# A change to a kernel

A Trainium2 kernel in raw Bass. Each change is traced through the code before it is run; then its result is given, and at the end why.

## The inputs

The reference program's inputs, by name, type and shape:

~~~text
x: float32 [1, 2048, 256]
ctx_1024: float32 [1, 1601, 256]
mask_1x1xSxS2_ik0: int32 [1, 1, 2048, 1601]
L0_attn_Wq: float32 [256, 256]
L0_attn_Wk: float32 [256, 256]
L0_attn_Wv: float32 [256, 256]
L0_attn_q_gamma: float32 [16]
L0_attn_q_beta: float32 [16]
L0_attn_k_gamma: float32 [16]
L0_attn_k_beta: float32 [16]
L0_attn_Wo: float32 [256, 256]
L0_attn_bo: float32 [256]
L0_xattn_Wq: float32 [256, 256]
L0_xattn_bq: float32 [256]
L0_xattn_Wk: float32 [256, 256]
L0_xattn_bk: float32 [256]
L0_xattn_Wv: float32 [256, 256]
L0_xattn_bv: float32 [256]
L0_xattn_Wo: float32 [256, 256]
L0_xattn_bo: float32 [256]
L0_ffn_weight: float32 [256, 256]
L0_ffn_bias: float32 [256]
L1_attn_w_attn: float32 [768, 256]
L1_attn_b_attn: float32 [768]
L1_attn_w_proj: float32 [256, 256]
L1_attn_b_proj: float32 [256]
L1_attn_w_fc: float32 [1024, 256]
L1_attn_b_fc: float32 [1024]
L1_attn_w_mlp_proj: float32 [256, 1024]
L1_attn_b_mlp_proj: float32 [256]
L1_xattn_q_w: float32 [256, 256]
L1_xattn_q_b: float32 [256]
L1_xattn_k_w: float32 [256, 256]
L1_xattn_k_b: float32 [256]
L1_xattn_v_w: float32 [256, 256]
L1_xattn_v_b: float32 [256]
L1_xattn_o_w: float32 [256, 256]
L1_xattn_o_b: float32 [256]
L1_ffn_gate_w: float32 [8, 256]
L1_ffn_gate_bias: float32 [8]
L1_ffn_w1: float32 [8, 512, 256]
L1_ffn_w2: float32 [8, 256, 512]
L1_ffn_w3: float32 [8, 512, 256]
L1_ffn_sw1: float32 [512, 256]
L1_ffn_sw2: float32 [256, 512]
L1_ffn_sw3: float32 [512, 256]
~~~

## The kernel

This version passes the check below. Parts that the changes do not touch are left out, as marked.

~~~python
from contextlib import ExitStack, contextmanager
import numpy as np
import concourse.bass as bass
from concourse import mybir
F32 = mybir.dt.float32
BF16 = mybir.dt.bfloat16
F32R = mybir.dt.float32r
I32 = mybir.dt.int32
I16 = mybir.dt.int16
FP8 = mybir.dt.float8e4
ALU = mybir.AluOpType
ACT = mybir.ActivationFunctionType
AX = mybir.AxisListType.X
RMAX = bass.bass_isa.ReduceOp.max
P = 128
S = 2048
S2 = 1601
D = 256
H = 16
HD = D // H
NT = S // P
NT2 = -(-S2 // P)
NC = D // P
CH = 512
HALF = S // 2
KQ = HD * 6
KM = KQ + 3
Q_SCALE = HD ** -0.5
FF = 4 * D
NE = 9
INTER = 512
# ... lines 32 to 38 stand in the diff
@contextmanager
def phase(nc):
    number = nc.next_id()
    turns = PHASES_SO_FAR[id(nc)] = PHASES_SO_FAR.get(id(nc), 0) + 1
    first = FIRST_SEMAPHORE + PHASE_SEMAPHORES * (turns % 2)
    sems = []
    def sem(name):
        assert len(sems) < PHASE_SEMAPHORES
        sems.append(nc.alloc_semaphore(name=f"{name}_{number}", num=first + len(sems)))
        return sems[-1]
# ... lines 49 to 52 left out
class Chain:
    def __init__(self, eng, sem, start=0):
        self.eng, self.sem, self.n = eng, sem, start
    def link(self, ins):
        self.n += 1
        ins.then_inc(self.sem, 1)
        self.eng.wait_ge(self.sem, self.n)
def load_phase(nc, e):
    with phase(nc) as sem:
        loaded = sem("loaded")
        with nc.Block() as block:
            @block.sync
            def _(sp):
# ... lines 66 to 68 left out
                for dst, src in pairs:
                    sp.dma_start(dst, src).then_inc(loaded, 16)
# ... lines 71 to 80 left out
def attention_phase(nc, e, keys, causal, masked, loads, query, key, value, ahead, projection, normed, eps, kept=None,
                    masks_ahead=False, select=False, later=(), prefetch=()):
# ... lines 83 to 86 left out
        for half in range(2):
# ... lines 88 to 90 left out
    ns = len(slots)
# ... lines 92 to 95 left out
    nu = len(units)
    pieces_max = max(u[1] for u in units) + 1
    M_BANKS, S_FIRST, O_BANK, P_SLOTS = 3, 3, 7, 4
# ... lines 99 to 112 left out
    before = {n: share[ring[i - 1]] if i else 0 for i, n in enumerate(ring)}
    early_units = share[ns - 1]
    with ExitStack() as held, phase(nc) as sem:
        number = nc.next_id()
        slots_memory = held.enter_context(nc.sbuf_tensor(f"parts_{number}", [P, SLOTS * 5 * CH // 2], F32))[:, :]
# ... lines 118 to 123 left out
        unit_ready, unit_used, parts_set = sem("unit_ready"), sem("unit_used"), sem("parts_set")
        s_ready, exp_done, pv_done = sem("s_ready"), sem("exp_done"), sem("pv_done")
        front_made, v_kept, v_shifted, o_copied = sem("front_made"), sem("v_kept"), sem("v_shifted"), sem("o_copied")
        loaded, high, rest_made, middle, low = (sem(n) for n in ("loaded", "high", "rest_made", "middle", "low"))
        stored = [sem(f"stored{i}") for i in range(SLOTS)]
        o_out = [sem(f"o_out{i}") for i in range(2)]
        later_in, pads_set = sem("later_in"), sem("pads_set")
        sums_in, rec_made, rec_out, scaled = sem("sums_in"), sem("rec_made"), sem("rec_out"), sem("scaled")
# ... lines 132 to 138 stand in the diff
        O_PS = e.ps[:, O_BANK, :]
        heads_out = [slots_memory[:, c * S:(c + 1) * S] for c in range(NC)]
# ... lines 141 to 157 stand in the diff
            return e.ps[:, first:first + 2, :].rearrange("p a b -> p (a b)")
        def front_bank(item):
            return e.ps[:, S_FIRST + place[item] % FRONT, :]
        def store(eng, i):
            job, dst, o, a, n = work[i]
            eng.wait_ge(high, i + 1)
            eng.wait_ge(middle, i + 1)
            eng.wait_ge(low, i + 1)
            eng.dma_start(dst[8 * o:8 * o + 8, :, :, a:a + n].rearrange("h d s t -> (h d) s t"),
                          parts[:, i % SLOTS, :, 0:n]).then_inc(stored[i % SLOTS], 16)
        def stored_until(eng, count):
            for j in range(SLOTS):
# ... lines 170 to 175 stand in the diff
                def load(h):
                    b = h % 3
                    if keys % P and h < 3:
                        sp.wait_ge(pads_set, b + 1)
                    if h >= 3:
                        sp.wait_ge(s_ready, (h - 2) * ns)
                    row = 0
                    for n in (3, 2, 1):
                        for i in range(n):
                            sp.dma_start(ks[b][row:row + HD, 0:keys], e.kd[h, :, 3 - n, 0:keys]).then_inc(stack_in[b], 16)
                            sp.dma_start(qs[b][row:row + HD, :], e.qd[h, :, i, :]).then_inc(stack_in[b], 16)
# ... lines 187 to 193 left out
                        sp.dma_start(e.md[2 * i:2 * i + 2].rearrange("s t (b c) -> b (s t) c", b=4),
                                     e.mturn[:, 32 * i:32 * i + 32]).then_inc(max_out, 16)
                    sp.wait_ge(max_out, 32 * (h + 1))
                    sp.dma_start(qs[b][KQ:KM, :], e.md[0:3].rearrange("s t c -> s (t c)")).then_inc(max_in, 16)
# ... lines 198 to 224 stand in the diff
                    sp.dma_start(dst, src).then_inc(ahead_in, 16)
                for i in range(0, len(work), 2):
                    store(sp, i)
                    if i == n_first + 2:
                        stored_until(sp, n_first)
# ... lines 230 to 242 stand in the diff
                        for dst, src in later[2 * h - 4:2 * h - 2]:
                            sp.dma_start(dst, src).then_inc(later_in, 16)
                    if h == 9:
# ... lines 246 to 259 stand in the diff
                if masks_ahead:
                    sp.wait_ge(mask_chain, NT + 2 * NT2)
                for dst, src in prefetch:
                    sp.dma_start(dst, src).then_inc(fetched, 16)
                if prefetch:
                    sp.wait_ge(fetched, 16 * len(prefetch))
            @block.gpsimd
            def _(pool):
# ... lines 268 to 270 left out
                if v_bias:
                    if loads:
                        pool.wait_ge(loaded, 16 * len(loads))
                    shift = e.bv_row.rearrange("p (h d) -> p h d", h=H)
                    for t, (a, n) in enumerate(k_tiles):
                        pool.wait_ge(v_kept, t + 1)
                        nc.gpsimd.tensor_tensor(e.values[0:n, t, :, 0:HD], e.values[0:n, t, :, 0:HD],
                                                shift[0:n], ALU.add).then_inc(v_shifted, 1)
                def add_bias(t):
                    nc.gpsimd.tensor_tensor(residual[:, t, :], e.x_nat[:, t, :], e.b_row, ALU.add).then_inc(biased, 1)
# ... lines 281 to 284 left out
                if masks_ahead:
# ... lines 286 to 288 left out
                    for t in range(NT):
# ... lines 290 to 294 left out
                        if t < NT2:
                            rows = min(P, S2 - t * P)
                            nc.gpsimd.dma_start(given[0:rows, 0:S], e.d["maskT"][t * P:t * P + rows, :]).then_inc(mask_in, 16)
# ... lines 298 to 302 left out
                if select:
                    for h in range(H):
                        for n, (kt, rows, half, first, diagonal, last) in enumerate(slots):
                            if diagonal:
                                pool.wait_ge(exp_done, h * ns + n + 1)
# ... lines 308 to 313 left out
            def _(act):
                def copy_out(h):
                    act.wait_ge(pv_done, (h + 1) * nk)
                    if h >= 2:
                        act.wait_ge(o_out[h % 2], 80 * (h // 2))
                    nc.scalar.activation(e.osb[h % 2], O_PS, ACT.Copy).then_inc(o_copied, 1)
                def cut_high(i):
                    (w, bias, src), dst, o, a, n = work[i]
                    act.wait_ge(front_made, place["cut", i] + 1)
                    if i >= SLOTS:
                        act.wait_ge(stored[i % SLOTS], 16 * (i // SLOTS))
                    nc.scalar.activation(parts[:, i % SLOTS, 0, 0:n], front_bank(("cut", i))[:, 0:n], ACT.Identity,
                                         bias=0.0 if bias is None else bias[:, o:o + 1]).then_inc(high, 1)
                def cut_middle(i):
                    n = work[i][-1]
                    act.wait_ge(rest_made, i + 1)
                    nc.scalar.activation(parts[:, i % SLOTS, 1, 0:n], rest[:, i % SLOTS, 0:n], ACT.Copy).then_inc(middle, 1)
                if loads:
                    act.wait_ge(loaded, 16 * len(loads))
                for kind, i in front:
# ... lines 334 to 339 left out
                    else:
# ... lines 341 to 343 left out
                        nc.scalar.activation(e.values[0:n, i, :, 0:HD], source, ACT.Copy).then_inc(v_kept, 1)
                for h in range(H):
                    for n, (kt, rows, half, first, diagonal, last) in enumerate(slots):
                        g = h * ns + n
# ... lines 348 to 351 left out
                        nc.scalar.activation(e.prob[tile % P_SLOTS][0:rows, half * HALF + first:(half + 1) * HALF],
                                             S_PS(g)[0:rows, first:HALF], ACT.Exp, scale=Q_SCALE).then_inc(exp_done, 1)
                        if n == 0 and h:
                            copy_out(h - 1)
# ... lines 356 to 372 stand in the diff
                        nc.scalar.activation(e.xT[:, 0, (g - 1) * CH:g * CH], e.ps[:, PAIR_BANKS[2 * g - 2], :], ACT.Copy)
                act.wait_ge(turned_back, 2 * g + 1)
                nc.scalar.activation(e.xT[:, 0, g * CH:(g + 1) * CH], e.ps[:, PAIR_BANKS[2 * g], :], ACT.Copy)
            @block.tensor
            def _(pe):
# ... lines 378 to 399 left out
                def unit(h, u):
# ... lines 401 to 404 left out
                    if g >= M_BANKS:
                        pe.wait_ge(unit_used, g - M_BANKS + 1)
# ... lines 407 to 415 left out
                def scores(h, n):
                    kt, rows, half, first, diagonal, _ = slots[n]
# ... lines 418 to 442 left out
                def product(h, n):
                    kt, rows, _, _, _, _ = slots[n]
                    tile = h * nk + kt
                    pe.wait_ge(exp_done, h * ns + n + 1)
# ... lines 447 to 451 left out
                    for j in range(4):
# ... lines 453 to 456 left out
                        last = nc.tensor.matmul(O_PS[quarter(j, HD + 1), b0 * P:CH], e.values[0:rows, kt, h, :],
                                                weights[0:rows, b0:4, j, :], start=(kt == 0), stop=end)
                    last.then_inc(pv_done, 1)
                def open_totals(t):
                    bank = e.ps[:, PAIR_BANKS[t // 2], :]
                    nc.tensor.matmul(bank, e.ident, residual[:, t:t + 2, :].rearrange("p t c -> p (t c)"), start=True, stop=False)
# ... lines 463 to 473 stand in the diff
                        bank = e.ps[:, PAIR_BANKS[2 * g + c], :]
                        for i in range(4):
                            last = nc.tensor.transpose(bank[:, i * P:(i + 1) * P], normed[:, 4 * g + i, c * P:(c + 1) * P], e.ident)
                        last.then_inc(turned_back, 1)
                for kind, i in front:
                    if loads and (kind, i) == front[len(work) if work[0][0][0] is None else 0]:
                        pe.wait_ge(loaded, 16 * len(loads))
                    made(kind, i)
                for u in range(nu):
# ... lines 483 to 489 left out
                pe.wait_ge(parts_set, 4)
# ... lines 491 to 493 left out
                for h in range(H):
                    for n in range(ns):
                        if n + 2 < ns:
                            scores(h, n + 2)
                        elif h + 1 < H:
                            scores(h + 1, n + 2 - ns)
                        turned = h + (1 if n <= turn else 2)
                        now = range(before[n], share[n]) if turned < H else range(0)
                        middle = -(-len(now) // 2)
                        for u in now[:middle]:
                            unit(turned, u)
                        if slots[n][5]:
# ... lines 506 to 540 stand in the diff
                    (w, bias, src), dst, o, a, n = work[i]
                    bank = front_bank(("cut", i))[:, 0:n]
                    dve.wait_ge(high, i + 1)
                    if i >= SLOTS:
                        dve.wait_ge(low, i - SLOTS + 1)
                    if bias is None:
                        nc.vector.tensor_tensor(rest[:, i % SLOTS, 0:n], bank, parts[:, i % SLOTS, 0, 0:n],
# ... lines 548 to 552 left out
                def cut_low(i):
                    n = work[i][-1]
                    dve.wait_ge(middle, i + 1)
                    nc.vector.tensor_tensor(parts[:, i % SLOTS, 2, 0:n], rest[:, i % SLOTS, 0:n],
                                            parts[:, i % SLOTS, 1, 0:n], ALU.subtract).then_inc(low, 1)
                def unit(h, u):
# ... lines 559 to 561 left out
                    src = e.ps[:, g % M_BANKS, 0:w]
                    dst = e.mpart[h % 2][:, t, piece:piece + 1]
                    if masked:
                        if g >= 4:
                            dve.wait_ge(unit_used, g - 3)
                        nc.vector.tensor_tensor_reduce(out=e.scrap[:, g % 4, 0:w], in0=src, in1=e.mask_add[:, t, a:a + w],
                                                       scale=1.0, scalar=-3.0e38, op0=ALU.add, op1=ALU.max,
                                                       accum_out=dst).then_inc(unit_used, 1)
                    else:
                        nc.vector.tensor_reduce(dst, src, AX, ALU.max).then_inc(unit_used, 1)
                def finish_max(h, step):
                    high, middle, low = (e.mneg[:, i * NT:(i + 1) * NT] for i in range(3))
                    if step == 0:
                        dve.wait_ge(unit_used, (h + 1) * nu)
# ... lines 576 to 580 left out
                    elif step == 2:
                        made = nc.vector.scalar_tensor_tensor(out=e.mrest, in0=e.mfin, scalar=-1.0, in1=high,
# ... lines 583 to 585 left out
                    elif step == 4:
                        made = nc.vector.tensor_tensor(low, e.mrest, middle, ALU.subtract)
                    elif step == 5:
                        if h:
                            dve.wait_ge(max_out, 32 * h)
                        made = nc.vector.transpose(e.mturn, e.mneg)
                    made.then_inc(max_chain, 1)
                def invert(c):
                    dve.wait_ge(sums_in, 16 * (c + 1))
# ... lines 595 to 604 stand in the diff
                    turn = e.scrap_last[:, b * P:(b + 1) * P]
                    nc.vector.reciprocal(turn, e.ps[:, 0, chunks[b]]).then_inc(inverted, 1)
                    dve.wait_ge(inverted, b + 1)
# ... lines 608 to 615 stand in the diff
                    last.then_inc(measured, 1)
                def centre_of(g):
                    four = slice(4 * g, 4 * g + 4)
                    dve.wait_ge(rooted, g + 2)
                    nc.vector.reciprocal(e.rstd[:, four], e.std[:, four]).then_inc(centre, 1)
                    dve.wait_ge(centre, 2 * g + 1)
                    nc.vector.scalar_tensor_tensor(out=shift[:, four], in0=e.mv[:, four, 0], scalar=-1.0, in1=e.rstd[:, four],
                                                   op0=ALU.mult, op1=ALU.mult).then_inc(centre, 1)
# ... lines 624 to 638 left out
                for m in e.mpart:
                    nc.vector.memset(m, -3.0e38).then_inc(parts_set, 1)
                nc.vector.memset(e.values[:, :, :, HD], 1.0).then_inc(parts_set, 1)
                nc.vector.memset(e.mneg[:, 3 * NT:], 0.0)
                nc.vector.memset(O_PS, 0.0).then_inc(parts_set, 1)
                dve.wait_ge(parts_set, 4)
                for u in range(nu):
                    unit(0, u)
                for h in range(1, H):
                    for u in range(nu):
                        if u < MAX_STEPS:
# ... lines 650 to 679 stand in the diff
    G = 4
    N = G * 2 * H
    groups = NT // G
    with phase(nc) as sem:
        loaded, made, centred, squared, spread, rooted, inverse, scaled = (sem(n) for n in (
            "loaded", "made", "centred", "squared", "spread", "rooted", "inverse", "scaled"))
        x_in = sem("x_in")
        chain_sem, pool_sem, spread_tables = sem("chain"), sem("pool_chain"), sem("spread_tables")
        with nc.Block() as block:
# ... lines 689 to 696 left out
            def rows(tile):
                return tile.rearrange("p (r d) -> p r d", d=HD)
            @block.sync
            def _(sp):
                for dst, src in loads[:2]:
                    sp.dma_start(dst, src.rearrange("(k p) o -> p k o", p=P)).then_inc(loaded, 16)
                for dst, src in loads[2:]:
                    sp.dma_start(dst, src).then_inc(loaded, 16)
                for dst, name in small:
                    sp.dma_start(dst, e.d[name].partition_broadcast(P)).then_inc(loaded, 16)
                sp.dma_start(e.x_nat, e.d["x"].rearrange("(t p) c -> p t c", p=P)).then_inc(x_in, 16)
# ... lines 708 to 721 left out
            def _(act):
                for g in range(groups):
# ... lines 724 to 728 left out
                    nc.scalar.activation(e.r_std[g % 2], e.r_var[g % 2], ACT.Sqrt, bias=e.eps5, scale=1.0 / HD).then_inc(rooted, 1)
            @block.gpsimd
            def _(pool):
                chain = Chain(pool, pool_sem)
                for g in range(groups):
# ... lines 734 to 740 left out
                    nc.gpsimd.tensor_tensor(four, four, e.beta.unsqueeze(1).broadcast_to([P, G, 2 * D]), ALU.add).then_inc(scaled, 1)
            @block.vector
            def _(dve):
# ... lines 744 to 749 left out
                def norm(g):
# ... lines 751 to 753 left out
                    nc.vector.scalar_tensor_tensor(out=rows(e.r_xc[g % 2]), in0=e.r_sum[g % 2].unsqueeze(2).broadcast_to([P, N, HD]),
                                                   scalar=-1.0 / HD, in1=ps, op0=ALU.mult, op1=ALU.add).then_inc(centred, 1)
# ... lines 756 to 758 left out
                    nc.vector.tensor_reduce(e.r_var[g % 2], rows(e.r_sq[g % 2]), AX, ALU.add).then_inc(spread, 1)
                    dve.wait_ge(rooted, g + 1)
                    nc.vector.reciprocal(e.r_inv[g % 2], e.r_std[g % 2]).then_inc(inverse, 1)
                def rotate(g):
                    dve.wait_ge(scaled, g + 1)
# ... lines 764 to 782 left out
def output_phase(nc, e, loads, products, addend, bias_row, total, normed, eps, scale=None, turn=True, prefetch=()):
    with phase(nc) as sem:
        loaded, made, used, biased = sem("loaded"), sem("made"), sem("used"), sem("biased")
        measured, rooted, chain_sem = sem("measured"), sem("rooted"), sem("chain")
        normed_sem, turned, fetched = sem("normed"), sem("turned"), sem("fetched")
        groups = [(c, g) for g in range(NT // 4) for c in range(NC)] if turn else []
        with nc.Block() as block:
# ... lines 790 to 794 left out
            def _(sp):
# ... lines 796 to 799 left out
                if prefetch:
                    sp.wait_ge(fetched, 16 * len(prefetch))
# ... lines 802 to 861 left out
def fp8_phase(nc, e):
    with phase(nc) as sem:
        amax, chain_sem, reduced = sem("amax"), sem("chain"), sem("reduced")
        piece_done, piece_steps = [sem(f"piece_done{k}") for k in range(2)], [0, 0]
        with nc.Block() as block:
# ... lines 867 to 874 left out
            def _(dve):
# ... lines 876 to 886 left out
                for pair in range(0, len(jobs), 2):
                    two = []
# ... lines 889 to 905 left out
def mlp_phase(nc, e):
    nf = FF // P
    with phase(nc) as sem:
        up_ready, act_done, down_ready, added = (sem(n) for n in ("up_ready", "act_done", "down_ready", "added"))
# ... lines 910 to 955 left out
def moe_phase(nc, e):
# ... lines 957 to 961 left out
    with phase(nc) as sem, nc.sbuf_tensor(f"w2_{nc.next_id()}", [P, E * ni * D], F32) as w2_memory, \
            nc.sbuf_tensor(f"shared_h_{nc.next_id()}", [P, ni * CH], F32) as h_memory:
# ... lines 964 to 968 left out
        rows_set, columns_set, summed, listed = sem("rows_set"), sem("columns_set"), sem("summed"), sem("listed")
# ... lines 970 to 977 left out
        measured, rooted, shifted, normed_sem, stored = (sem(n) for n in ("measured", "rooted", "shifted", "normed", "stored"))
# ... lines 979 to 988 left out
        def out_bank(i):
            return e.ps[:, 6 + i % 2, 0:D]
        def shared_bank(g):
            return e.ps[:, 4 + g % 3, 0:D]
        with nc.Block() as block:
# ... lines 994 to 1044 left out
            def _(pe):
# ... lines 1046 to 1111 left out
                def start_of(i, which):
                    at = which * PAIR_TILES + i
# ... lines 1114 to 1196 left out
            def _(dve):
                chain = Chain(dve, chain_sem)
                def gate_step(n):
# ... lines 1200 to 1247 left out
                    elif n <= 6:
                        half = slice((n - 5) * NT, (n - 4) * NT)
# ... lines 1250 to 1253 left out
                    elif n == 7:
                        dve.wait_ge(summed, 1)
                        chain.link(nc.vector.tensor_copy(e.token_rows, token_sums[:, PAIR_TILES:]))
                        nc.vector.scalar_tensor_tensor(out=e.token_of, in0=token_sums[:, 0:PAIR_TILES], scalar=float(P),
                                                       in1=e.token_rows, op0=ALU.mult, op1=ALU.add).then_inc(listed, 1)
# ... lines 1259 to 1272 left out
                def gated(c, i):
# ... lines 1274 to 1277 left out
                    nc.vector.tensor_tensor(shared_h[c % 2][:, i, :], e.gated_s[k % 2], b_bank(k), ALU.mult).then_inc(h_made, 1)
                def add(c, t):
                    g = c * 4 + t
                    dve.wait_ge(y_ready, g + 1)
                    nc.vector.tensor_tensor(e.cn[:, g, :], shared_bank(g), e.x_nat[:, g, :], ALU.add).then_inc(y_added, 1)
                def keep_out(i):
# ... lines 1284 to 1286 left out
                    nc.vector.tensor_copy(e.pair_y[i % 2], out_bank(i)).then_inc(out_kept, 1)
# ... lines 1288 to 1308 left out
                for i in range(PAIR_TILES + 1):
                    if i < PAIR_TILES:
# ... lines 1311 to 1314 left out
                        nc.vector.tensor_tensor(e.pair_h[i % 2], e.gated_s[i % 2], b_bank(i), ALU.mult).then_inc(pair_h, 1)
# ... lines 1316 to 1328 left out
                def normalise(g):
# ... lines 1330 to 1332 left out
                    for t in range(4 * g, 4 * g + 4):
                        nc.vector.tensor_scalar(e.x_nat[:, t, :], e.cn[:, t, :], e.mv[:, t, 0:1], e.rstd[:, t:t + 1],
                                                ALU.subtract, ALU.mult).then_inc(normed_sem, 1)
# ... lines 1336 to 1348 left out
def build(nc, dram, out):
    e = Env()
    e.d, e.out = dram, out
    with ExitStack() as ctx, ExitStack() as early:
        def sb(name, cols, dt=F32, rows=P, until=ctx):
            return until.enter_context(nc.sbuf_tensor(name, [rows, cols], dt))[:, :]
# ... lines 1355 to 1359 left out
        e.sd, e.rd = dr("sums", (H, S), F32), dr("sums_inverse", (H, S), F32)
# ... lines 1361 to 1364 left out
        e.x_nat = natural(sb("x_nat", NT * D))
        e.xT = halves(sb("xT", NC * S))
        e.cn = natural(sb("cn", NT * D))
# ... lines 1368 to 1371 left out
        e.ident = sb("ident", P)
        e.ident16, e.big16 = sb("ident16", P, BF16), sb("big16", P, BF16)
        e.upper16, e.lower16 = sb("upper16", P, BF16), sb("lower16", P, BF16)
        e.b_row = sb("b_row", D)
        e.bv_row = sb("bv_row", D)
        bcol = sb("bcol", 4)
        e.bq_col, e.bk_col = bcol[:, 0:2], bcol[:, 2:4]
        e.mpart = [sb(f"mpart{i}", NT * 4).rearrange("p (t i) -> p t i", i=4) for i in range(2)]
        e.ones_row = sb("ones_row", P, F32, 1)
        e.mfin = sb("mfin", NT)
        e.mneg, e.mturn, e.mrest = sb("mneg", 4 * NT, BF16), sb("mturn", 4 * NT, BF16), sb("mrest", NT)
        e.scrap_last = e.osb[0]
# ... lines 1384 to 1390 stand in the diff
        e.qscale, e.descale, e.descale2 = small[:, 8:10], small[:, 10:12], small[:, 12:13]
        e.ps = ctx.enter_context(nc.psum_tensor("ps", [P, 8, CH], F32))
        e.pair_weight = sb("pair_weight", 2 * NT)
        e.pair_place = sb("pair_place", 2 * NT, I32)
        e.token_of = sb("token_of", PAIR_TILES, I32)
        e.tile_start = sb("tile_start", 2 * PAIR_TILES, I32, 1)
        arena = sb("arena", 19500, until=early)
        wbuf = sb("wbuf", 4 * 2 * D, until=early)
# ... lines 1399 to 1404 left out
        at = NT * S2 // 2
# ... lines 1406 to 1433 left out
        e.middle = natural(take(NT * D))
# ... lines 1435 to 1487 left out
        def mat(dst, name):
            return dst, d[name].rearrange("(k p) o -> p k o", p=P)
        def row(dst, name):
            return dst, d[name].partition_broadcast(P)
# ... lines 1492 to 1499 left out
        first_cross = ["L0_xattn_" + n for n in ("Wq", "bq", "Wk", "bk", "Wv", "bv", "Wo", "bo")]
        second_cross = ["L1_xattn_" + n for n in ("q_w", "q_b", "k_w", "k_b", "v_w", "v_b", "o_w", "o_b")]
        def cross_weights(names):
            wq, bq, wk, bk, wv, bv = names[:6]
            return [(e.ctxT, d["ctxT"].rearrange("(k p) t -> p k t", p=P)), mat(wq_a, wq), mat(wk_a, wk),
                    col(e.bq_col, bq), col(e.bk_col, bk), mat(e.w_v, wv), row(e.bv_row, bv)]
        def cross(names, masked, later=(), prefetch=()):
# ... lines 1507 to 1518 stand in the diff
        w, b = d["L1_attn_w_attn"], d["L1_attn_b_attn"]
        output_phase(nc, e, [], quantised, e.x_nat, e.b_row, e.x_nat, e.x_nat, e.eps5, scale=e.descale2,
                     turn=False,
                     prefetch=[(e.w_a, w[:, 0:2 * D].rearrange("(k p) o -> p k o", p=P)),
                               (e.bq_col, d["L1_attn_b_attn_col"][:, 0:NC]),
                               (e.bk_col, d["L1_attn_b_attn_col"][:, NC:2 * NC]),
                               (e.w_v, w[:, 2 * D:3 * D].rearrange("(k p) o -> p k o", p=P)),
                               (e.bv_row, b[2 * D:3 * D].partition_broadcast(P))])
# ... lines 1527 to 1533 stand in the diff
        output_phase(nc, e, [], None, None, None, e.x_nat, e.x_nat, e.eps5, prefetch=cross_weights(second_cross))
        cross(second_cross, False, later=expert_loads())
        moe_phase(nc, e)
_TRANSPOSED = ["L0_attn_Wq", "L0_attn_Wk", "L0_attn_Wv", "L0_attn_Wo", "L0_xattn_Wq", "L0_xattn_Wk",
               "L0_xattn_Wv", "L0_xattn_Wo", "L0_ffn_weight", "L1_attn_w_attn", "L1_attn_w_proj",
               "L1_attn_w_fc", "L1_attn_w_mlp_proj", "L1_ffn_gate_w"]
_PLAIN = ["L0_attn_q_gamma", "L0_attn_q_beta", "L0_attn_k_gamma", "L0_attn_k_beta", "L0_attn_bo",
          "L0_xattn_bv", "L0_xattn_bo", "L0_ffn_bias", "L1_attn_b_attn",
          "L1_attn_b_proj", "L1_attn_b_mlp_proj", "L1_xattn_q_w", "L1_xattn_k_w", "L1_xattn_v_w", "L1_xattn_v_b", "L1_xattn_o_w", "L1_xattn_o_b",
          "L1_ffn_gate_bias"]
_COLUMNS = ["L0_xattn_bq", "L0_xattn_bk", "L1_attn_b_attn", "L1_attn_b_fc", "L1_xattn_q_b", "L1_xattn_k_b"]
def constants():
    f = np.float32
    rows, cols = np.arange(P)[:, None], np.arange(P)[None, :]
# ... lines 1548 to 1576 left out
        both = np.concatenate([a["L1_ffn_" + name], a["L1_ffn_s" + name][None]])
# ... lines 1578 to 1586 left out
~~~

## The check

Each version is built for the chip and then run in the instruction-level simulator with its race detector on. The run must end, and the outputs must be finite and agree with the reference within bounds. A version can fail by a data race, a semaphore race, a deadlock, NaN or inf, wrong values, a read of memory that it has not written, or a refusal by the build. The simulator fills memory that was never written with NaN and refuses most reads of bytes that still belong to an earlier tile. The race detector takes semaphore waits and drains, with what follows from them, as order. Queue order serves between TensorE's matmuls and transposes, except in the row-tile case below; on another engine it does not order a compute instruction's write after an earlier compute instruction's read, whatever the distance. It also counts as data races, when nothing orders them, two engines on one PSUM bank and 32-partition quadrant, reads included; two matmuls from different row tiles of one tiling mode into one bank and quadrant; and two Pool instructions in which different Q7 cores both read or both write the same 16 partitions, the cores being counted from each operand's start partition. A wait on an engine's compute instruction covers its earlier compute instructions. Most reads of SBUF or PSUM bytes last written under another tensor's name are refused, padding included.

## Change 1, to the kernel above

~~~diff
--- before.py
+++ after.py
@@ -32,7 +32,7 @@
 MASKED = -float(2 ** 30)
 SLOTS = 4
 PAIR_TILES = (2 * S + (NE - 1) * (P - 1)) // P
-FIRST_SEMAPHORE, PHASE_SEMAPHORES = 146, 54
+FIRST_SEMAPHORE, PHASE_SEMAPHORES = 142, 56
 PHASES_SO_FAR = {}
 def tiles(n, w):
     return [(a, min(w, n - a)) for a in range(0, n, w)]
@@ -132,7 +132,8 @@
         rec_in = [sem(f"rec_in{c}") for c in range(NC)]
         biased, o_weights_in, sums_spread, inverted = sem("biased"), sem("o_weights_in"), sem("sums_spread"), sem("inverted")
         last_scaled, summed, measured, rooted = sem("last_scaled"), sem("summed"), sem("measured"), sem("rooted")
-        cleared, centre, normed_sem, counted = sem("cleared"), sem("centre"), sem("normed"), sem("counted")
+        last_in = [sem(f"last_in{i}") for i in range(2)]
+        centre, normed_sem, counted, added = (sem(n) for n in ("centre", "normed", "counted", "added"))
         turned_back, fetched = sem("turned_back"), sem("fetched")
         ahead_in, mask_in, mask_chain, selected = sem("ahead_in"), sem("mask_in"), sem("mask_chain"), sem("selected")
         v_weights, v_source, v_bias = value
@@ -141,17 +142,18 @@
         at = NC * S
         w_out = slots_memory[:, at:at + NC * D].rearrange("p (k n) -> p k n", k=NC)
         at += NC * D
-        sums = [slots_memory[:, at + c * P:at + c * P + w] for c, w in enumerate((P, P - HD))]
-        last_row, shift = sums[0], slots_memory[:, SLOTS * 5 * CH // 2 - NT:]
+        sums = [slots_memory[:, at + c * P:at + c * P + P] for c in range(NC)]
+        last_row, shift = sums[0], e.shift
         rec = [stacks[1 + c].bitcast(F32) for c in range(NC)]
-        w_last = rec[0][:, 0:4 * D].rearrange("p (j n) -> p j n", j=4)
         rows_of, heads_of = (P, P - HD), (slice(0, 8), slice(8, H - 1))
         residual = e.x_nat if kept is None else kept
         PAIR_BANKS = (1, 2, 3, 4, 5, 6, O_BANK, 0)
-        EARLY_PAIRS = 2
+        OPENED = 4
         of_O = e.osb[(H - 1) % 2]
         def out_bank(t):
             return e.ps[:, PAIR_BANKS[t // 2], (t % 2) * D:(t % 2) * D + D]
+        def total(t):
+            return out_bank(t) if t < 2 * OPENED else residual[:, t, :]
         MAX_STEPS = 6
         def S_PS(g):
             first = S_FIRST + 2 * (g % 2)
@@ -170,6 +172,13 @@
                 eng.wait_ge(stored[j], 16 * len(range(j, count, SLOTS)))
         def quarter(j, rows=32):
             return slice(32 * j, 32 * j + rows)
+        def place_last(eng, half, some):
+            eng.wait_ge(last_scaled, 2 * half + 2)
+            eng.wait_ge(scaled, 2 * NC)
+            two = slice(2 * half, 2 * half + 2)
+            for j in some:
+                eng.dma_start(heads_out[1][7:P:8, :].rearrange("d (b j c) -> d b j c", j=4, c=P)[:, two, j, :],
+                              of_O[quarter(j, HD), :].rearrange("d (b c) -> d b c", c=P)[:, two, :]).then_inc(last_in[half], 16)
         with nc.Block() as block:
             @block.sync
             def _(sp):
@@ -198,27 +207,28 @@
                 def keep_out(h):
                     sp.wait_ge(o_copied, h + 1)
                     src = e.osb[h % 2]
-                    row = h % 8 * HD
-                    for j in range(4):
-                        sp.dma_start(heads_out[h // 8][row:row + HD, :].rearrange("d (b j c) -> d b j c", j=4, c=P)[:, :, j, :],
-                                     src[quarter(j, HD), :].rearrange("d (b c) -> d b c", c=P)).then_inc(o_out[h % 2], 16)
                     sp.dma_start(e.sd[h].rearrange("(b j c) -> j b c", j=4, c=P),
                                  src[HD:P:32, :].rearrange("j (b c) -> j b c", c=P)).then_inc(o_out[h % 2], 16)
+                    for j in range(4):
+                        sp.dma_start(heads_out[h // 8][h % 8:P:8, :].rearrange("d (b j c) -> d b j c", j=4, c=P)[:, :, j, :],
+                                     src[quarter(j, HD), :].rearrange("d (b c) -> d b c", c=P)).then_inc(o_out[h % 2], 16)
                 def heads_stored(count):
                     for b in range(2):
                         sp.wait_ge(o_out[b], 80 * len(range(b, count, 2)))
                 def load_sums(c):
                     heads_stored(heads_of[c].stop)
-                    sp.dma_start(sums[c], e.sd[heads_of[c]].rearrange("h s -> (h s)").rearrange("(p n) -> p n", p=P)).then_inc(sums_in, 16)
+                    if c:
+                        sp.wait_ge(parts_set, 5)
+                    sp.dma_start(sums[c][0:rows_of[c]], e.sd[heads_of[c]].rearrange("h (a n) -> (h a) n", n=P)).then_inc(sums_in, 16)
                 def store_inverse(c):
                     sp.wait_ge(rec_made, c + 1)
-                    sp.dma_start(e.rd[heads_of[c]].rearrange("h s -> (h s)").rearrange("(p n) -> p n", p=P), sums[c]).then_inc(rec_out, 16)
+                    sp.dma_start(e.rd[8 * c:8 * c + 8].rearrange("h (a n) -> (h a) n", n=P), sums[c]).then_inc(rec_out, 16)
                 def load_inverse(c):
                     sp.wait_ge(rec_out, 16 * (c + 1))
                     sp.wait_ge(s_ready, (14 + c) * ns)
                     for a in range(0, S, HALF):
-                        src = e.rd[heads_of[c], a:a + HALF].unsqueeze(1).broadcast_to([rows_of[c] // HD, HD, HALF])
-                        sp.dma_start(rec[c][0:rows_of[c], a:a + HALF], src).then_inc(rec_in[c], 16)
+                        src = e.rd[8 * c:8 * c + 8, a:a + HALF].unsqueeze(0).broadcast_to([HD, 8, HALF])
+                        sp.dma_start(rec[c][:, a:a + HALF], src).then_inc(rec_in[c], 16)
                 for dst, src in loads:
                     sp.dma_start(dst, src).then_inc(loaded, 16)
                 for dst, src in ahead:
@@ -230,13 +240,16 @@
                         load(0)
                 stored_until(sp, len(work))
                 load(1)
-                sp.dma_start(w_out, projection).then_inc(o_weights_in, 16)
+                for c in range(NC):
+                    sp.dma_start(w_out[:, c, :], projection[c * P:(c + 1) * P].rearrange("(h d) o -> d h o", d=HD)).then_inc(o_weights_in, 16)
                 place_max(0)
                 for h in range(H):
                     if h + 2 < H:
                         load(h + 2)
                     if h:
                         keep_out(h - 1)
+                    if h == 14:
+                        load_inverse(0)
                     if h + 1 < H:
                         place_max(h + 1)
                     if h >= 2:
@@ -246,14 +259,11 @@
                         load_sums(0)
                     elif h == 11:
                         store_inverse(0)
-                    elif h == 14:
-                        load_inverse(0)
                 load_sums(1)
                 store_inverse(1)
                 load_inverse(1)
-                sp.wait_ge(cleared, 1)
-                for j in range(4):
-                    sp.dma_start(w_last[quarter(j, HD), j, :], projection[P - HD:P, 1, :]).then_inc(o_weights_in, 16)
+                for half in range(2):
+                    place_last(sp, half, (0, 1))
                 sp.wait_ge(later_in, 16 * len(later))
                 sp.wait_ge(ahead_in, 16 * len(ahead))
                 sp.wait_ge(pv_done, H * nk)
@@ -356,17 +366,19 @@
                 copy_out(H - 1)
                 nc.scalar.activation(e.std, e.eps5.broadcast_to([P, NT]), ACT.Sqrt).then_inc(rooted, 1)
                 act.wait_ge(rooted, 1)
+                for half in range(2):
+                    place_last(act, half, (2, 3))
                 for g in range(NT // 4):
                     four = slice(4 * g, 4 * g + 4)
                     act.wait_ge(measured, g + 1)
                     nc.scalar.activation(e.std[:, four], e.mv[:, four, 1], ACT.Sqrt, bias=eps).then_inc(rooted, 1)
-                    if kept is not None:
+                    if kept is not None and g < OPENED // 2:
                         for t in range(4 * g, 4 * g + 4, 2):
                             both = e.ps[:, PAIR_BANKS[t // 2], :].rearrange("p (t c) -> p t c", t=2)
                             nc.scalar.activation(kept[:, t:t + 2, :], both, ACT.Copy)
                     act.wait_ge(centre, 2 * g + 2)
-                    for t in range(4 * g, 4 * g + 4):
-                        nc.scalar.activation(normed[:, t, :], out_bank(t), ACT.Identity, scale=e.rstd[:, t:t + 1],
+                    for t in range(4 * g, 4 * g + (4 if g < 3 else 2)):
+                        nc.scalar.activation(normed[:, t, :], total(t), ACT.Identity, scale=e.rstd[:, t:t + 1],
                                              bias=shift[:, t:t + 1]).then_inc(normed_sem, 1)
                     if g:
                         act.wait_ge(turned_back, 2 * g - 1)
@@ -463,11 +475,9 @@
                     for i in range(2):
                         add_heads(t + i, 0)
                 def add_heads(t, c):
-                    if c and t == 0:
-                        pe.wait_ge(scaled, 2 * NC)
-                    rows = rows_of[c]
-                    nc.tensor.matmul(out_bank(t), heads_out[c][0:rows, t * P:(t + 1) * P], w_out[0:rows, c, :],
-                                     start=False, stop=False)
+                    opens, closes = t >= 2 * OPENED and c == 0, c == NC - 1 and (t >= 2 * OPENED or t % 2 == 1)
+                    return nc.tensor.matmul(out_bank(t), heads_out[c][:, t * P:(t + 1) * P], w_out[:, c, :],
+                                            start=opens, stop=closes)
                 def turn_back(g):
                     pe.wait_ge(normed_sem, 4 * g + 4)
                     for c in range(NC):
@@ -506,35 +516,31 @@
                             product(h, n)
                         for u in now[middle:]:
                             unit(turned, u)
-                        if h == H - 1 and n == ns - 4:
-                            pe.wait_ge(o_weights_in, 16)
-                            pe.wait_ge(biased, NT)
-                            pe.wait_ge(unit_used, H * nu)
-                            pe.wait_ge(scaled, NC)
-                            for t in range(0, 2 * EARLY_PAIRS, 2):
-                                open_totals(t)
-                for t in range(2 * EARLY_PAIRS):
-                    add_heads(t, 1)
-                pe.wait_ge(o_weights_in, 80)
+                pe.wait_ge(o_weights_in, 16 * NC)
+                pe.wait_ge(biased, NT)
+                pe.wait_ge(unit_used, H * nu)
+                pe.wait_ge(scaled, NC)
+                open_totals(0)
                 pe.wait_ge(o_copied, H)
+                pe.wait_ge(parts_set, 6)
                 nc.tensor.matmul(e.ps[:, 0, :], last_row, of_O, start=True, stop=True).then_inc(sums_spread, 1)
                 pe.wait_ge(exp_done, H * ns)
-                for b in range(4):
-                    for t in range(4 * b, 4 * b + 4, 2):
-                        if t >= 2 * EARLY_PAIRS:
-                            if t == NT - 2:
-                                pe.wait_ge(inverted, 4)
-                            open_totals(t)
-                            add_heads(t, 1)
-                            add_heads(t + 1, 1)
-                    pe.wait_ge(last_scaled, b + 1)
-                    for j in range(4):
-                        t = 4 * b + j
-                        nc.tensor.matmul(out_bank(t), of_O[:, b * P:(b + 1) * P], w_last[:, j, :],
-                                         start=False, stop=(t % 2 == 1)).then_inc(summed, 1)
-                    if b:
-                        turn_back(b - 1)
-                turn_back(3)
+                for t in range(2, 2 * OPENED, 2):
+                    open_totals(t)
+                pe.wait_ge(scaled, 2 * NC)
+                pe.wait_ge(last_in[0], 16 * 4)
+                for t in range(2 * OPENED):
+                    add_heads(t, 1).then_inc(summed, 1)
+                pe.wait_ge(last_in[1], 16 * 4)
+                for t in range(2 * OPENED, NT):
+                    if t == NT - 2:
+                        pe.wait_ge(inverted, 4)
+                    add_heads(t, 0)
+                    add_heads(t, 1).then_inc(summed, 1)
+                    if t == NT - 4:
+                        turn_back(0)
+                for g in range(1, 4):
+                    turn_back(g)
             @block.vector
             def _(dve):
                 def cut_rest(i):
@@ -595,10 +601,9 @@
                     nc.vector.reciprocal(sums[c], sums[c]).then_inc(rec_made, 1)
                 def scale(c):
                     dve.wait_ge(rec_in[c], 16 * NC)
-                    rows = rows_of[c]
                     for a in range(0, S, HALF):
-                        nc.vector.tensor_tensor(heads_out[c][0:rows, a:a + HALF], heads_out[c][0:rows, a:a + HALF],
-                                                rec[c][0:rows, a:a + HALF], ALU.mult).then_inc(scaled, 1)
+                        nc.vector.tensor_tensor(heads_out[c][:, a:a + HALF], heads_out[c][:, a:a + HALF],
+                                                rec[c][:, a:a + HALF], ALU.mult).then_inc(scaled, 1)
                 def invert_last(b):
                     if b == 0:
                         dve.wait_ge(sums_spread, 1)
@@ -608,8 +613,13 @@
                     nc.vector.tensor_tensor(of_O[:, chunks[b]], of_O[:, chunks[b]], turn, ALU.mult).then_inc(last_scaled, 1)
                 def measure(g):
                     for t in range(4 * g, 4 * g + 4):
-                        dve.wait_ge(summed, t - t % 2 + 2)
-                        nc.vector.bn_stats(e.stats[:, t, :], out_bank(t)).then_inc(counted, 1)
+                        if t < 2 * OPENED:
+                            dve.wait_ge(summed, t - t % 2 + 2)
+                        else:
+                            dve.wait_ge(summed, t + 1)
+                            nc.vector.tensor_tensor(total(t), out_bank(t), residual[:, t, :], ALU.add).then_inc(added, 1)
+                            dve.wait_ge(added, t - 2 * OPENED + 1)
+                        nc.vector.bn_stats(e.stats[:, t, :], total(t)).then_inc(counted, 1)
                     for t in range(4 * g, 4 * g + 4):
                         dve.wait_ge(counted, t + 1)
                         last = nc.vector.bn_aggr(e.mv[:, t, :], e.stats[:, t, :])
@@ -650,30 +660,31 @@
                             finish_max(h - 1, u)
                         unit(h, u)
                         if h == 12 and u == MAX_STEPS:
+                            nc.vector.memset(sums[1], 1.0).then_inc(parts_set, 1)
                             invert(0)
                 for step in range(MAX_STEPS):
                     finish_max(H - 1, step)
                 scale(0)
-                dve.wait_ge(scaled, NC)
-                nc.vector.memset(rec[0][:, 0:4 * D], 0.0).then_inc(cleared, 1)
                 nc.vector.tensor_copy(last_row.rearrange("p (j r) -> p j r", j=4),
-                                      e.ident.rearrange("p (j r) -> p j r", j=4)[:, :, HD:HD + 1].broadcast_to([P, 4, P // 4]))
+                                      e.ident.rearrange("p (j r) -> p j r", j=4)[:, :, HD:HD + 1].broadcast_to([P, 4, P // 4])).then_inc(parts_set, 1)
                 invert(1)
                 scale(1)
                 chunks = [slice(b * P, (b + 1) * P) for b in range(4)]
-                invert_last(0)
-                invert_last(1)
+                for b in range(4):
+                    invert_last(b)
                 measure(0)
-                invert_last(2)
                 centre_of(0)
                 measure(1)
-                invert_last(3)
                 centre_of(1)
                 measure(2)
                 centre_of(2)
                 keep_turned(0)
                 measure(3)
                 centre_of(3)
+                for t in range(NT - 2, NT):
+                    dve.wait_ge(centre, 8)
+                    nc.vector.tensor_scalar(normed[:, t, :], total(t), e.rstd[:, t:t + 1], shift[:, t:t + 1],
+                                            ALU.mult, ALU.add).then_inc(normed_sem, 1)
                 for g in range(1, 4):
                     keep_turned(g)
 def rope_phase(nc, e):
@@ -1384,7 +1395,7 @@
         e.scrap = sb("scrap", 4 * CH, BF16).rearrange("p (s n) -> p s n", s=4)
         e.stats = sb("stats", NT * 6).rearrange("p (t s) -> p t s", s=6)
         e.mv = sb("mv", NT * 2).rearrange("p (t s) -> p t s", s=2)
-        e.std, e.rstd = sb("std", NT), sb("rstd", NT)
+        e.std, e.rstd, e.shift = sb("std", NT), sb("rstd", NT), sb("shift", NT)
         small = sb("small", 16)
         e.eps5, e.eps10 = small[:, 0:1], small[:, 1:2]
         e.amax, e.amax_all = small[:, 2:4], small[:, 4:6]
@@ -1507,12 +1518,12 @@
             wo, bo = names[6:]
             attention_phase(nc, e, S2, False, masked, [],
                             (wq_a, e.bq_col, e.xT), (wk_a, e.bk_col, e.ctxT), (e.w_v, e.ctxT, True),
-                            [row(e.b_row, bo)], mat(None, wo)[1], e.x_nat, e.eps5, later=later, prefetch=prefetch)
+                            [row(e.b_row, bo)], d[wo], e.x_nat, e.eps5, later=later, prefetch=prefetch)
         load_phase(nc, e)
         rope_phase(nc, e)
         attention_phase(nc, e, S, True, False, [mat(e.w_v, "L0_attn_Wv")],
                         (None, None, e.qkn[:, :, 0:D]), (None, None, e.qkn[:, :, D:2 * D]), (e.w_v, e.xT, False),
-                        [row(e.b_row, "L0_attn_bo")], mat(None, "L0_attn_Wo")[1], e.x_nat, e.eps5, masks_ahead=True,
+                        [row(e.b_row, "L0_attn_bo")], d["L0_attn_Wo"], e.x_nat, e.eps5, masks_ahead=True,
                         prefetch=cross_weights(first_cross))
         cross(first_cross, True, prefetch=[mat(wq_a, "L0_ffn_weight"), row(e.b_row, "L0_ffn_bias")])
         fp8_phase(nc, e)
@@ -1527,7 +1538,7 @@
         output_phase(nc, e, [], None, None, None, e.x_nat, e.cn, e.eps10)
         attention_phase(nc, e, S, True, False, [],
                         (wq_a, e.bq_col, e.xT), (wk_a, e.bk_col, e.xT), (e.w_v, e.xT, True),
-                        [row(e.b_row, "L1_attn_b_proj")], mat(None, "L1_attn_w_proj")[1], e.cn, e.eps10, kept=e.middle,
+                        [row(e.b_row, "L1_attn_b_proj")], d["L1_attn_w_proj"], e.cn, e.eps10, kept=e.middle,
                         select=True, prefetch=[mat(e.w_fc, "L1_attn_w_fc"), mat(e.w_mp, "L1_attn_w_mlp_proj"),
                                                col(e.b_fc, "L1_attn_b_fc"), row(e.b_row, "L1_attn_b_mlp_proj")])
         mlp_phase(nc, e)
~~~

### Trace

1. The diff, hunk by hunk.
- Constants: semaphores start at 142, 56 per phase.
- Semaphores: `cleared` goes; `last_in[0..1]` and `added` come.
- Views: `sums[1]` grows to 128 columns; `shift` moves to `e.shift`; `w_last` goes; `OPENED = 4`; `total(t)` is PSUM for t < 8, `residual` otherwise.
- `place_last`: DMAs `of_O` into `heads_out[1][7:P:8]`, on `last_in`.
- SP helpers: head rows become `h % 8:P:8`; `sums`, `rd` and `rec` are reshaped; new wait `parts_set` 5.
- SP body: two `w_out` DMAs; `load_inverse(0)` moves before `place_max(15)`.
- SP tail: `place_last` for j = 0, 1.
- ACT tail: `place_last` for j = 2, 3; `kept` copies only for g < 2; 14 normalisations.
- `add_heads`: 128 rows, new `start`/`stop`.
- PE tail: reordered; tiles 8 to 15 open their own groups.
- `scale`: all 128 partitions.
- `measure`: for t ≥ 8, adds the PSUM tile to `residual`.
- DVE tail: memset of `sums[1]`, `parts_set` 5 and 6, two normalisations.
- Build: `shift` tensor of 64 bytes per partition; `projection` passed as the plain matrix.

2. Semaphore numbers. An odd phase uses 198 to 253, under the 256 of the hardware. The phase gains a net two, and 54 + 2 = 56 matches the assert. Whether 142 to 145 are free is decided in lines left out or in the builder.

3. Do the layouts agree? `heads_out[h // 8][h % 8:P:8]` puts element d of head h on partition 8d + h % 8. The `w_out` source `"(h d) o -> d h o"` is [16, 8, 256], again partition 8d + h. The `rec` source is `broadcast_to([HD, 8, HALF])`, so partition 8d + h gets head h's inverse. `"h (a n) -> (h a) n"` gives 128 rows for 8 heads and 112 for 7, equal to `rows_of`. The partition step stands in dim 0 of DMA operands only. All three agree.

4. `sums[1]`, columns 4736 to 4863 of `slots_memory` (at = 4096 + 512 = 4608, plus 128). DVE memsets it to 1.0 at h = 12 and raises `parts_set` to 5. SP waits for 5, then loads rows 0 to 111. `invert(1)` waits `sums_in` 32, which follows from that wait, so rows 112 to 127 are read after the memset. Head 15's row in `e.rd` becomes 1.0. The `tensor_copy` into `last_row` gives 6, and `pe.wait_ge(parts_set, 6)` precedes its use. It overwrites `sums[0]` after `store_inverse(0)` has read it, through `rec_out` 16, then `rec_in[0]`, which `scale(0)` waits for. That chain also replaces the removed `dve.wait_ge(scaled, NC)`.

5. Does `scale(1)` read unwritten bytes? Partitions 7, 15, …, 127 of columns 2048 to 4095 are not written by `keep_out`, which ends at head 14. They belong to `slots_memory`. Its 5120 columns fit 4 × 3 × 512 bf16 of `parts` plus 4 × 512 fp32 of `rest`, both written by the front cuts on all partitions. The views are in lines left out. On that sum the bytes are finite leftovers under the same name, multiplied by 1.0 and then replaced. The `store` DMAs that read them are covered by `stored_until(sp, len(work))` before `load_inverse`.

6. Moved `load_inverse(0)`. It waits `rec_out` 16 (issued at h = 11) and `s_ready` 14·ns. `keep_out(13)` just before it waited `o_copied` 14, which follows head 14's first exp. Neither needs `place_max(15)`, so no cycle forms.

7. `place_last`. It waits `last_scaled` 2 or 4 and `scaled` 4, so the write follows `scale(1)` and the read follows `invert_last`. Each half gets two DMAs from SP and two from ACT, 64 in all, and PE waits `16 * 4`, the full count. Tile t = 4b + j, so t < 8 needs half 0 and t ≥ 8 half 1. ACT's waits depend on `sums_spread`, hence on `o_copied` 16, which ACT has already issued. These waits can all be met.

8. Opened tiles 0 to 7 use banks 1, 1, 2, 2, 3, 3, 4, 4. Bank 1 opens after `unit_used` H·nu, and banks 2 to 4 after `exp_done` H·ns. `summed` runs 1 to 8. DVE waits `t - t % 2 + 2`: 2 for t = 0 and 1, 8 for t = 6 and 7. Each bank is complete before it is read.

9. Tiles 8 to 15 use banks 5, 5, 6, 6, 7, 7, 0, 0. Bank 7 is free after `o_copied` 16, and bank 0 after `inverted` 4 at t = 14. For t = 9, `start=True` clears the written-bits of bank 5 but not the data, and tile 8's group is closed, so the values hold.
Is DVE kept off a bank that PE still writes? PE issues `add_heads(8, 0)`, then `add_heads(8, 1)` with `summed` 9, then `add_heads(9, 0)` and `add_heads(9, 1)` into bank 5, columns 256 to 511, with no wait between. DVE at t = 8 runs `dve.wait_ge(summed, t + 1)`, which is 9, and reads `out_bank(8)`, bank 5, columns 0 to 255, on all quadrants. The Trainium skill, "PSUM — Partial Sum Buffer", states that two engines on one bank and quadrant collide even at disjoint columns.

10. Does an earlier DVE wait cover tile 9's matmuls? `measure(1)` reaches `summed` 8. `centre_of(1)` waits `rooted` 3, the Sqrt of g = 1, which ACT issues before its `turned_back` wait of that trip. Behind it stand `measured` 2, `centre` 2, `last_scaled` 4 and `scaled` 4, none of which follows `summed` 10. In the other direction, PE has no wait on `added` or `counted`. The read of tile 8 and the writes of tile 9 are unordered. The pairs 10/11 (bank 6, wait 11) and 14/15 (bank 0, wait 15) repeat it. For 12/13 (bank 7, wait 13), `turn_back(0)` sits between the two tiles, so a wait on `turned_back` 1 or 2 does not reach tile 13.

11. Remaining places. `added` is waited at 1 for t = 8 and 8 for t = 15, ordering `bn_stats` after the add. `residual` is covered by PE's `biased` wait through `summed`. `normed_sem` gets 14 from ACT and 2 from DVE. DVE's two need `centre` 8, hence `rooted` 5, which follows ACT's twelfth increment, so the wait for 12 is unambiguous, and 16 is the total. `turn_back(0)` at t = 12 needs only tiles 0 to 3, so it cannot block. `turn_back(2)` writes banks 5 and 6 after `normed_sem` 12, which follows `measure(2)`. `e.shift` is written in `centre_of` before the `centre` waits. `kept` tiles 8 to 15 are written by the DVE add.

12. Weighing. Layouts, counts and the other waits close on printed lines. The semaphore base and the leftover bytes of step 5 rest on unseen lines and are only possible faults. The missing order between DVE's read of bank 5 at t = 8 and PE's writes for t = 9 stands in the printed code whatever the schedule, and is met in the tail of the first attention phase. The forecast is a data race, reported as a PSUM bank conflict.

Verdict before the run: it fails with a data race (chance of passing: 6 in 100).

### Result

The version failed with a data race.

~~~text
PsumBankConflict: PSUM bank conflict (core 0): DVE READ(ps) and the earlier PE WRITE(ps) both use PSUM bank 5, partitions 0-31, and nothing orders them: the earlier instruction is PE instruction #8249 and engine DVE is only synchronized with PE instructions through #8247.
Prior Instruction I-11904 :  PE Matmult out=[dt.float32@ps_set+2816:[[4096, 128], [1, 256]]] in=[dt.float32@parts_304_set+4352:[[5120, 128], [1, 256]], dt.float32@parts_304_set+3200:[[5120, 128], [1, 128]]] start_tensor_calc=False stop_tensor_calc=True tile_size=(128, 128) tile_position=(0, 0)  update:S[summed_303]++1
Current Instruction I-13595 : DVE TensorTensor wait:S[summed_303]>=9 out=[dt.float32@x_nat_set+2048:[[4096, 128], [1, 256]]] in=[dt.float32@ps_set+2560:[[4096, 128], [1, 256]], dt.float32@x_nat_set+2048:[[4096, 128], [1, 256]]] op=AluOpType.add  update:S[added_303]++1
~~~

## Trying a fix

Steps 9 and 10 found this. The DVE TensorTensor with `summed_303` >= 9 is the add for tile 8, covered only through PE #8247; the earlier PE Matmult #8249, which also updates `summed_303`, is tile 9's last one, in the same PSUM bank 5.

~~~diff
--- before.py
+++ after.py
@@ -617,5 +617,5 @@
                             dve.wait_ge(summed, t - t % 2 + 2)
                         else:
-                            dve.wait_ge(summed, t + 1)
+                            dve.wait_ge(summed, t - t % 2 + 2)
                             nc.vector.tensor_tensor(total(t), out_bank(t), residual[:, t, :], ALU.add).then_inc(added, 1)
                             dve.wait_ge(added, t - 2 * OPENED + 1)
~~~

DVE now waits 10, 12, 14 and 16 for the four late pairs, so both tiles of a bank are complete before either is read. PE reaches each count without needing the read: `turn_back(0)` needs only tiles 0 to 3, and `inverted` 4 precedes `measure(0)`. No memory or count total changes. What remains is a second fault in a later phase or in lines left out, which the first stop may have hidden; the other orders recounted from printed lines close. Chance of passing: 86 in 100.

The patched version passed the check.

The run confirms that the order supplied is enough for the simulator's check; the patched version was not run on a chip. The patch cures the fault. It gives up the overlap of an even tile's add and `bn_stats` with the matmuls of the odd tile beside it; the overlap of those matmuls with the add's PSUM read was the fault. `turn_back(0)` writes banks 1 and 2 and was no part of the fault. DVE may still add one pair while PE fills the next bank. The waits for the later pairs were not tested apart from the first.

## Why change 1 failed

The deciding rule is that PSUM is guarded by bank and quadrant, not by address; it comes from the Trainium skill, "PSUM — Partial Sum Buffer". Before the change, `measure` waited `t - t % 2 + 2` for every tile, so both tiles of a bank were complete before `measure` read it. By that page a chip is harmed when the two accesses overlap: a collision error is raised and the reader mostly gets wrong data.

The trace in hindsight. Steps 9 and 10 decided the case, and they hold on this point. The repeats at tiles 10/11, 12/13 and 14/15 were not reported, since the run stopped at the first; the patched version waits for both tiles there too. Step 2 (semaphores from 142) and step 5 (leftover bytes on head 15's partitions) rested on left-out lines. The patched version keeps both unchanged and passed, which settles them for the simulator's check only. The last sentence of step 4 is wrong, without effect on the verdict: the removed `dve.wait_ge(scaled, NC)` held the memset of `rec[0]` behind the reads in `scale(0)`. It has no replacement and needs none, since that memset went with it.

To carry over. When tiles share one PSUM bank and quadrant, check the order of a reader on another engine against every matmul into that bank and quadrant, not only against those of its own columns. Each such matmul must be ordered against the read by semaphore waits or drains, with what follows from them: for instance, be covered by the reader's wait or itself wait for the read.
